# A change to a kernel

A Trainium2 kernel in raw Bass. Each change is traced through the code before it is run; then its result is given, and at the end why.

## The inputs

From the reference program:

~~~python
kernel_name = 'mk_hybrid_d1_jaxref_r8_9cba43'
~~~

The reference program's inputs, by name, type and shape:

~~~text
L0_attn_a_x: float32 [32, 256, 128]
L0_attn_a_Wq: float32 [128, 128]
L0_attn_a_Wk: float32 [128, 128]
L0_attn_a_Wv: float32 [128, 128]
L0_attn_a_Walpha: float32 [128, 16]
L0_attn_a_Wbeta: float32 [128, 16]
L0_attn_a_A_log: float32 [16]
L0_attn_a_dt_bias: float32 [16]
L0_attn_a_Wgate: float32 [128, 128]
L0_attn_a_Wout: float32 [128, 128]
L0_attn_a_rms_w: float32 [8]
L0_attn_b_W_qkv: float32 [128, 384]
L0_attn_b_W_q_lsr: float32 [16, 8, 32]
L0_attn_b_W_k_lsr: float32 [16, 8, 32]
L0_attn_b_lsr_core: float32 [16, 32]
L0_attn_b_W_o: float32 [128, 128]
L0_ffn_Wg: float32 [128, 8]
L0_ffn_W1: float32 [8, 128, 512]
L0_ffn_b1: float32 [8, 512]
L0_ffn_W2: float32 [8, 512, 128]
L0_ffn_b2: float32 [8, 128]
~~~

## The kernel

This version passes the check below. Parts that the changes do not touch are left out, as marked.

~~~python
import math
from contextlib import ExitStack
import concourse.bass as bass
from concourse import mybir
F32 = mybir.dt.float32
F16 = mybir.dt.float16
BF16 = mybir.dt.bfloat16
ALU = mybir.AluOpType
ACT = mybir.ActivationFunctionType
AX_X = mybir.AxisListType.X
P = 128
E = 128
H = 16
D = E // H
B = 32
T = 256
HG = 4
HL = H // HG
TC = 16
NC = T // TC
Q = 4
W = TC * B
SD = HL * D * D
LN_EPS = 1e-5
# ... lines 25 to 47 stand in the diff
    def __init__(self, nc):
        self.nc, self.stack, self.all = nc, ExitStack(), []
    def get(self, name):
        self.all.append(self.stack.enter_context(self.nc.semaphore(name)))
# ... lines 52 to 59 left out
def setup_masks(nc, ctx, ident, head_ones):
    masks = ctx.enter_context(nc.semaphore("masks"))
    with nc.Block() as block:
        @block.gpsimd
        def _(pool):
            pool.memset(ident[:, :], 0.0).then_inc(masks, 1)
            pool.memset(head_ones[:, :], 1.0).then_inc(masks, 1)
# ... lines 67 to 75 left out
def scan(nc, ctx, A, ident, head_ones, bank, folding, raw):
    with ExitStack() as tmp:
        def sb(name, shape, dt=F32):
            return tmp.enter_context(nc.sbuf_tensor(name, shape, dt))
        def sem(name):
            return ctx.enter_context(nc.semaphore(name))
        ps_t, ps_k, ps_q, ps_d, ps_a, ps_g, ps_n, ps_o = bank
        eps_ln = sb("eps_ln", [P, 1])
        eps_rms = sb("eps_rms", [P, 1])
        one = sb("one", [P, 1])
        floor, minus_floor = sb("floor", [P, 1]), sb("minus_floor", [P, 1])
        wout_rms = sb("wout_rms", [P, E])
        k_bias = sb("k_bias", [P, 1])
# ... lines 89 to 95 stand in the diff
        xres = [sb(f"xres{p}", [P, Q, E]) for p in range(2)]
        x1 = [sb(f"x1_{p}", [P, Q, E]) for p in range(2)]
# ... lines 98 to 117 stand in the diff
        decayed = sb("decayed", [P, SD])
        sq = sb("sq", [P, TC, SD])
        osq = sb("osq", [P, W])
        olog, orinv, ounit, oE, og = (sb(n, [P, W]) for n in ("olog", "orinv", "ounit", "oE", "og"))
        consts = sem("consts")
        weights = sem("weights")
        per_head = sem("per_head")
        out_weights = sem("out_weights")
        neg_a_exp = sem("neg_a_exp")
# ... lines 127 to 132 stand in the diff
        centered = sem("centered")
        prep_dve, post_dve, prep_act, post_act, prep_pe, post_pe, prep_pool, post_pool = (
            sem(n) for n in ("prep_dve", "post_dve", "prep_act", "post_act", "prep_pe", "post_pe",
                             "prep_pool", "post_pool"))
# ... lines 137 to 140 left out
        sq_ready = sem("sq_ready")
        def prep_at(names, c, name):
            return c * len(names) + names.index(name) + 1
# ... lines 144 to 150 left out
        def ahead(i, p):
            if isinstance(i, int) and i == NC // 2 - 1 and p:
                return None
            return (i, 1) if p == 0 else (i + 1, 0)
# ... lines 155 to 158 left out
        xc = A["x"].rearrange("b (c q l) e -> c l b q e", q=Q, l=4)
# ... lines 160 to 162 left out
        def _(sp):
            def load(i, p):
                c = 2 * i + p
                wait(sp, prep_pe, prep_at(PREP_PE, c - 2, "xT") if not (isinstance(c, int) and c < 2) else 0)
                for l in range(4):
                    sp.dma_start(xin[p][32 * l:32 * l + 32, :, :], xc[c, l]).then_inc(x_in[p], 16)
            def load_res(i, p):
                c = 2 * i + p
                wait(sp, post_pe, prep_at(POST_PE, c - 2, "out") if not (isinstance(c, int) and c < 2) else 0)
                for l in range(4):
                    sp.dma_start(xres[p][32 * l:32 * l + 32, :, :], xc[c, l]).then_inc(x_res[p], 16)
            def store(i, p):
                c = 2 * i + p
                sp.wait_ge(post_act, prep_at(POST_ACT, c, "x1"))
# ... lines 177 to 186 stand in the diff
            sp.dma_start(wout[:, :], A["Wout"]).then_inc(out_weights, 16)
            for hh in range(H):
                sp.dma_start(rmsw[D * hh:D * hh + D, :], A["rms_w"].rearrange("(p o) -> p o", o=1)).then_inc(out_weights, 16)
            def chunk(i, p):
                if i + 1 < NC // 2:
                    load(i + 1, p)
                if not (isinstance(i, int) and i == NC // 2 - 1 and p == 1):
# ... lines 194 to 204 left out
        @block.gpsimd
        def _(pool):
            pool.memset(wab[:, :], 0.0).then_inc(consts, 1)
            pool.memset(eps_ln[:, :], LN_EPS).then_inc(consts, 1)
# ... lines 209 to 214 stand in the diff
            pool.memset(floor[:, :], 1e-24 * float(2 ** LOG_SHIFT)).then_inc(consts, 1)
            pool.memset(minus_floor[:, :], -1e-24).then_inc(consts, 1)
            folding.constants(pool)
            def prep(name, i, p):
                c = 2 * i + p
                g = nc.gpsimd
                if name == "gate":
                    pool.wait_ge(prep_act, prep_at(PREP_ACT, c, "gate_rows"))
# ... lines 223 to 237 stand in the diff
                                          kS[p][:, :].rearrange("p (th i) -> p th i", i=D),
                                          mab[p][:, :, :].rearrange("p t h -> p (t h)").unsqueeze(2)
                                          .to_broadcast([P, TC * HL, D]), ALU.mult)
                ins.then_inc(prep_pool, 1)
            def post(name, i, p):
                c = 2 * i + p
                if name == "o_unit":
                    pool.wait_ge(post_act, prep_at(POST_ACT, c, "o_rinv"))
                    ins = nc.gpsimd.tensor_tensor(ounit[:, :], oE[:, :], orinv[:, :], ALU.mult)
                else:
                    pool.wait_ge(post_pool, prep_at(POST_POOL, c, "o_unit"))
                    if not (isinstance(c, int) and c == 0):
                        pool.wait_ge(post_pe, prep_at(POST_PE, c - 1, "out"))
                    ins = nc.gpsimd.tensor_tensor(og[:, :], ounit[:, :], gE[p][:, :], ALU.mult)
                ins.then_inc(post_pool, 1)
            for name in PREP_POOL:
                prep(name, 0, 0)
            def chunk(i, p):
                c = 2 * i + p
# ... lines 257 to 263 stand in the diff
                    nc.gpsimd.tensor_tensor(
                        sq[:, t, :].rearrange("p (h i j) -> p h i j", h=HL, i=D),
                        states[:, t, :].rearrange("p (h i j) -> p h i j", h=HL, i=D),
                        qb.to_broadcast([P, HL, D, D]), ALU.mult).then_inc(sq_ready, 1)
# ... lines 268 to 279 left out
        def _(pe):
            def turn(i, p):
                c = 2 * i + p
                pe.wait_ge(x_in[p], 64 * (i + 1))
                if c > 0:
                    pe.wait_ge(prep_dve, prep_at(PREP, c - 1, "ab_scan"))
                for q in range(Q):
                    ins = nc.tensor.transpose(ps_t[:, P * q:P * q + P], xin[p][:, q, :], ident[:, :])
                ins.then_inc(prep_pe, 1)
            def center_and_square(i, p):
                c = 2 * i + p
# ... lines 291 to 297 stand in the diff
                nc.tensor.matmul(ps_q[:, :], mean_ones[:, :], xsq[:, :], start=True, stop=True).then_inc(prep_pe, 1)
            def prep(i, p):
# ... lines 300 to 324 stand in the diff
                if n == 0 and behind(i, p):
                    pe.wait_ge(post_dve, c)
                pe.wait_ge(sq_ready, c * TC + (n + 1) * w)
                sv = sq[:, n * w:(n + 1) * w, :].rearrange("p t (hi j) -> p (t hi) j", j=D)
# ... lines 329 to 332 left out
            def o_norm(i, p):
                c = 2 * i + p
                pe.wait_ge(post_act, prep_at(POST_ACT, c, "o_sq"))
                nc.tensor.matmul(ps_o[:, :], head_ones[:, :], osq[:, :], start=True, stop=True).then_inc(post_pe, 1)
            def out_proj(i, p):
                c = 2 * i + p
                pe.wait_ge(post_pool, prep_at(POST_POOL, c, "o_gated"))
                pe.wait_ge(post_act, prep_at(POST_ACT, c, "o_log"))
# ... lines 341 to 344 left out
                    ins = nc.tensor.matmul(ps_o[:, P * q:P * q + P], og[:, P * q:P * q + P], wout_rms[:, :],
                                           start=False, stop=(q == Q - 1))
                ins.then_inc(post_pe, 1)
# ... lines 348 to 356 stand in the diff
                if ahead(i, p):
                    center_and_square(*ahead(i, p))
                if behind(i, p):
                    o_sum(*behind(i, p), OQ - 1)
                if ahead(i, p):
                    prep(*ahead(i, p))
                if behind(i, p):
                    bi, bp = behind(i, p)
                    if not (isinstance(i, int) and i == 0):
# ... lines 366 to 374 stand in the diff
                    out_proj(*behind(i, p))
                o_sum(i, p, 2)
                if i + 1 < NC // 2:
# ... lines 378 to 381 left out
            pe.wait_ge(post_act, prep_at(POST_ACT, NC - 2, "x1"))
# ... lines 383 to 385 left out
            out_proj(NC // 2 - 1, 1)
        @block.scalar
        def _(act):
# ... lines 389 to 404 stand in the diff
                elif name == "x_sq":
                    need(prep_pe, PREP_PE, "xc")
                    ins = nc.scalar.activation(xsq[:, :], ps_k[:, :], ACT.Square)
                elif name == "x_log":
                    need(prep_pe, PREP_PE, "var")
                    ins = nc.scalar.activation(xlog[:, :], ps_q[:, :], ACT.Ln, bias=eps_ln[:, :])
                elif name == "x_rinv":
                    need(prep_act, PREP_ACT, "x_log")
# ... lines 413 to 422 left out
                elif name == "gate_exp":
                    need(prep_act, PREP_ACT, "gate_abs")
                    ins = nc.scalar.activation(gexp[:, :], gabs[:, :], ACT.Exp, scale=-1.0)
                elif name == "gate_ln":
                    need(prep_act, PREP_ACT, "gate_exp")
                    ins = nc.scalar.activation(gln[:, :], gexp[:, :], ACT.Ln, bias=one[:, :])
                elif name == "gate_sig":
                    need(prep_dve, PREP, "gate_log")
                    if not (isinstance(c, int) and c == 0):
                        act.wait_ge(prep_pool, prep_at(PREP_POOL, c - 1, "gate"))
# ... lines 433 to 457 stand in the diff
                ins.then_inc(prep_act, 1)
            def post(name, i, p):
                c = 2 * i + p
                if name == "o_sq":
                    act.wait_ge(post_dve, prep_at(POST, c, "o_rows"))
                    ins = nc.scalar.activation(osq[:, :], oE[:, :], ACT.Square)
                elif name == "o_log":
                    act.wait_ge(post_pe, prep_at(POST_PE, c, "o_norm"))
                    ins = nc.scalar.activation(olog[:, :], ps_o[:, :], ACT.Ln, scale=1.0 / D, bias=eps_rms[:, :])
                elif name == "x1":
                    act.wait_ge(post_pe, prep_at(POST_PE, c, "out"))
# ... lines 469 to 471 left out
                else:
                    act.wait_ge(post_act, prep_at(POST_ACT, c, "o_log"))
# ... lines 474 to 477 left out
            def chunk(i, p):
                c = 2 * i + p
                for t in range(TC):
                    wait(act, state_ready, c * TC + t)
                    if t == 0:
                        act.wait_ge(prep_act, prep_at(PREP_ACT, c, "alpha"))
# ... lines 484 to 492 left out
                    if ahead(i, p):
                        for name in PREP_ACT:
                            if PREP_ACT_STEP[name] == t:
                                prep(name, *ahead(i, p))
            run_chunks(act, chunk)
            for name in POST_ACT:
# ... lines 499 to 505 stand in the diff
                def need(what):
                    dve.wait_ge(prep_dve, prep_at(PREP, c, what))
                def act_did(what):
                    dve.wait_ge(prep_act, prep_at(PREP_ACT, c, what))
                def pe_did(what):
                    dve.wait_ge(prep_pe, prep_at(PREP_PE, c, what))
                aview = aS[:, :].rearrange("p (t r) -> p t r", t=TC)
                def hl(x):
                    return x.unsqueeze(1).to_broadcast([P, TC, HL])
                v = nc.vector
                if name == "xn":
                    act_did("x_rinv")
                    ins = v.tensor_tensor(xn[:, :], ps_k[:, :], xrinv[:, :], ALU.mult)
                elif name == "v_scan":
                    pe_did("v")
                    ins = v.transpose(vS[:, :], ps_n[:, :])
# ... lines 522 to 550 stand in the diff
                elif name == "beta_den":
                    act_did("beta_exp")
                    ins = v.tensor_scalar(eb1[:, :, :], eb[:, :, :], -1.0, -1.0, ALU.mult, ALU.add)
                elif name == "minus_beta":
# ... lines 555 to 561 stand in the diff
                elif name == "u_rec":
                    need("u_plus_2")
                    ins = v.reciprocal(urec[:, :, :], u2[:, :, :])
                elif name == "s":
                    need("u_rec")
                    ins = v.tensor_tensor(s1[:, :, :], u[:, :, :], urec[:, :, :], ALU.mult)
                elif name == "s2":
# ... lines 569 to 581 left out
                elif name == "dt":
                    need("log1p")
                    ins = v.scalar_tensor_tensor(dtt[:, :, :], poly[:, :, :], 2.0, zp[:, :, :], ALU.mult, ALU.add)
                elif name == "decay_log":
                    need("dt")
                    ins = v.tensor_tensor(dlog[:, :, :], dtt[:, :, :], hl(neg_a[:, :]), ALU.mult)
                ins.then_inc(prep_dve, 1)
            def post(name, i, p):
                c = 2 * i + p
# ... lines 591 to 602 stand in the diff
            nc.vector.tensor_scalar(wout_rms[:, :], wout[:, :], rmsw[:, 0:1], None, ALU.mult).then_inc(wout_ready, 1)
            LINKS = 3
            def chunk(i, p):
                c = 2 * i + p
# ... lines 607 to 616 left out
                for t in range(TC):
# ... lines 618 to 623 left out
                    wait(dve, state_ready, c * TC + t)
                    if t == 0:
                        dve.wait_ge(prep_pool, prep_at(PREP_POOL, c, "k_scaled"))
                    v.tensor_tensor(prod[p][:, t, :, 0:D].rearrange("p (h i) j -> p h i j", h=HL), hij(prev),
                                    kabS[p][:, 32 * t:32 * t + 32].rearrange("p (h j) -> p h j", h=HL).unsqueeze(2)
                                    .to_broadcast([P, HL, D, D]), ALU.mult).then_inc(chain, 1)
                    side(4 * t)
                    dve.wait_ge(chain, base + 1)
                    v.tensor_reduce(delta, prod[p][:, t, :, :], AX_X, ALU.add).then_inc(chain, 1)
                    side(4 * t + 1)
                    dve.wait_ge(chain, base + 2)
                    v.tensor_tensor(hij(outer),
                                    delta.rearrange("p (h i) -> p h i", h=HL).unsqueeze(3)
                                    .to_broadcast([P, HL, D, D]), kt, ALU.mult).then_inc(chain, 1)
                    side(4 * t + 2)
                    dve.wait_ge(chain, base + 3)
                    dve.wait_ge(decay_ready, c * TC + t + 1)
                    if behind(i, p) and t % (TC // OQ) == 0:
                        dve.wait_ge(sq_ready, (c - 1) * TC + t + TC // OQ)
                    v.tensor_tensor(states[:, t, :], decayed[:, :], outer, ALU.add).then_inc(state_ready, 1)
# ... lines 644 to 651 left out
FC = F // P
NT = B * T // P
BS = 256
# ... lines 655 to 658 left out
TQ = 8
# ... lines 660 to 662 left out
SPLIT = 8.0
HSPLIT = 4.0
class Experts:
    def __init__(self, sb, sem):
        self.w1 = [sb(f"w1_{n}", [P, NX, FC, P], F16) for n in "hl"]
        self.w2 = [sb(f"w2_{n}", [P, NX, FC, P], F16) for n in "hl"]
# ... lines 669 to 677 left out
        self.before = sb("before", [P, P], F16)
# ... lines 679 to 689 left out
        self.A = A
# ... lines 691 to 696 left out
def setup_experts(nc, ctx, sb, open_block, A, X, early, ident, bank):
    def sem(name):
        return ctx.enter_context(nc.semaphore(name))
# ... lines 700 to 704 left out
        sem(n) for n in ("small_in", "b2_in", "high", "low", "masked", "iotas", "copied", "turned"))
    block = open_block()
    @block.sync
    def _(sp):
        sp.dma_start(X.wgate[:, :], A["Wg"]).then_inc(small_in, 16)
        sp.dma_start(biases[:, :], A["b1"].rearrange("e (c p) -> (e c) p", c=FC)).then_inc(small_in, 16)
        sp.dma_start(X.b2[:, :, :].rearrange("p e d -> p (e d)"),
                     A["b2"].rearrange("e d -> (e d)").partition_broadcast(P)).then_inc(b2_in, 16)
# ... lines 713 to 734 left out
    def _(act):
        for k, w in enumerate((X.w1, X.w2)):
            act.wait_ge(raw_in[k], 16)
            nc.scalar.activation(w[0][:, :, :, :].rearrange("p e c d -> p (e c d)"),
                                 raw[k][:, :, :].rearrange("p e f -> p (e f)"), ACT.Copy,
                                 scale=2.0 ** SPLIT).then_inc(high, 1)
# ... lines 741 to 769 left out
def ffn(nc, ctx, A, X, ident, bank, name, src, dst=None, early=None):
    with ExitStack() as tmp:
        def sb(n, shape, dt=F32):
            return tmp.enter_context(nc.sbuf_tensor(f"{name}_{n}", shape, dt))
        def sem(n):
            return own.get(f"{name}_{n}")
        own = Semaphores(nc)
        x_all = sb("x_all", [P, NT, E])
        xn = [sb(f"xn{p}", [P, Q, E]) for p in range(2)]
# ... lines 779 to 782 left out
        xT = [sb(f"xT{p}", [P, W]) for p in range(2)]
# ... lines 784 to 805 left out
        hh, hl = ([sb(f"{n}{p}", [P, FC, BS], F16) for p in range(2)] for n in ("hh", "hl"))
# ... lines 807 to 820 left out
        fetched, before = X.fetched, 32 * (NB // AHEAD) * X.calls
# ... lines 822 to 912 left out
        def _(pe):
# ... lines 914 to 938 left out
            nc.tensor.matmul(bank[3][:, :], X.before[:, :], mk, start=True, stop=True).then_inc(sums, 1)
            nc.tensor.matmul(bank[4][:, :], X.all16[:, :], mk, start=True, stop=True).then_inc(sums, 1)
# ... lines 941 to 1001 left out
        def _(act):
            nc.scalar.preload_act_table_set("natural_log_exp_and_others")
            act.wait_ge(eps_set, 2)
            def norm(i, p):
                g = 2 * i + p
                act.wait_ge(aggr, g + 1)
                nc.scalar.activation(lnv[p][:, :], mv[p][:, :, 1], ACT.Ln, bias=eps[:, :]).then_inc(rstd_s, 1)
                act.wait_ge(rstd_s, 2 * g + 1)
                nc.scalar.activation(rstd[p][:, :], lnv[p][:, :], ACT.Exp, scale=-0.5).then_inc(rstd_s, 1)
            def copy(i, p):
# ... lines 1012 to 1015 left out
                nc.scalar.activation(xT[p][:, :], bank[6 * p][:, :], ACT.Copy).then_inc(xTr, 1)
                act.wait_ge(xnr, g + 1)
                nc.scalar.dma_start(normt[g], xn[p][:, :, :]).then_inc(xn_kept[p], 16)
# ... lines 1019 to 1025 left out
            nc.scalar.activation(ex[:, :], d[:, :], ACT.Exp).then_inc(ex_s, 1)
            def is_tile(u):
                if u >= OH:
                    act.wait_ge(counted, u - OH + 1)
                for q in ACT_TILES:
                    t = u * TQ + q
                    ins = nc.scalar.activation(isa[u % OH][:, q, 1, :], X.slot_tile[:, :], ACT.Abs,
                                               scale=X.nth[:, t:t + 1], bias=minus_tile[:, t:t + 1])
                ins.then_inc(far, 1)
                act.wait_ge(far, u + 1)
                for q in ACT_TILES:
                    t = u * TQ + q
                    ins = nc.scalar.activation(isa[u % OH][:, q, 0, :], isa[u % OH][:, q, 1, :], ACT.Relu,
                                               scale=-1.0, bias=X.nth[:, t:t + 1])
# ... lines 1040 to 1042 left out
            def rows(i, p):
# ... lines 1044 to 1048 left out
                nc.scalar.activation(isa[u % OH][:, :, 1, :], isa[u % OH][:, :, 0, :], ACT.Copy, scale=X.row[:, :]).then_inc(rowed, 1)
# ... lines 1050 to 1058 left out
            def relu(i, p, e):
# ... lines 1060 to 1062 left out
                for c in range(FC):
                    act.wait_ge(h_ps, FC * j + c // 2 * 2 + 2)
                    nc.scalar.activation(h32[b][:, c, :], bank[2 + 2 * b + c // 2][:, BS * (c % 2):BS * (c % 2) + BS],
                                         ACT.Relu, bias=X.b1[:, bass.ds(e, 1), c],
                                         scale=2.0 ** (HSPLIT - SPLIT)).then_inc(h_relu, 1)
# ... lines 1068 to 1085 left out
        def _(dve):
# ... lines 1087 to 1148 left out
            dve.wait_ge(sums, 2)
# ... lines 1150 to 1174 left out
            def onehot(i, p):
# ... lines 1176 to 1178 left out
                for q in range(TQ):
                    at = bass.ds(u * TQ + q, 1)
# ... lines 1181 to 1227 left out
            def rows(i, p, e):
# ... lines 1229 to 1232 left out
                v.scalar_tensor_tensor(ys[p][:, :, :], bank[6 + b][:, 0:BS].rearrange("p (r d) -> p r d", d=P),
                                       2.0 ** (-HSPLIT - SPLIT), X.b2[:, bass.ds(e, 1), :].to_broadcast([P, BR, P]),
                                       ALU.mult, ALU.add).then_inc(ys_s, 1)
# ... lines 1236 to 1263 left out
TB = T // P
# ... lines 1265 to 1270 left out
        self.wq = [sb(f"wq_{n}", [P, HG, P], F16) for n in "hl"]
        self.wk = [sb(f"wk_{n}", [P, HG, P], F16) for n in "hl"]
        self.wv = [sb(f"wv_{n}", [P, P], F16) for n in "hl"]
# ... lines 1274 to 1276 left out
        self.k_bias = sb("k_const", [P, 1])
# ... lines 1278 to 1281 left out
class Folding:
    def __init__(self, nc, ctx, tmp, A, X, ident, head_ones, bank):
        def sb(name, shape, dt=F32):
            return tmp.enter_context(nc.sbuf_tensor(name, shape, dt, side="right"))
        def sem(name):
            return ctx.enter_context(nc.semaphore(name))
        self.nc, self.A, self.X, self.ident, self.head_ones = nc, A, X, ident, head_ones
# ... lines 1289 to 1292 left out
        self.core = sb("core", [P, DL])
# ... lines 1294 to 1305 left out
    def loads(self, sp):
        A = self.A
# ... lines 1308 to 1311 left out
        for h in range(H):
            sp.dma_start(self.core[D * h:D * h + D, :], A["core"][h, :].partition_broadcast(D)).then_inc(self.loaded, 16)
# ... lines 1314 to 1362 left out
    def queries(self, dve):
# ... lines 1364 to 1373 left out
        v.tensor_tensor(self.fold[:, :], self.ps_core[:, 0:P], self.head_ones[:, :], ALU.mult).then_inc(self.folded, 1)
# ... lines 1375 to 1408 left out
def attention(nc, ctx, A, X, experts, ident, bank, src, mid, dst):
    with ExitStack() as tmp:
        def sb(n, shape, dt=F32):
            return tmp.enter_context(nc.sbuf_tensor(f"att_{n}", shape, dt))
        def sem(n):
            return own.get(f"att_{n}")
# ... lines 1415 to 1423 left out
        xn = sb("xn", [P, TB, E])
# ... lines 1425 to 1457 left out
        def at(names, b, name):
# ... lines 1459 to 1489 left out
        def _(sp):
# ... lines 1491 to 1497 left out
            def load_res(i, p):
                b = NBUF * i + p
                if not under(b, 2):
                    sp.wait_ge(tail_dve, at(TAIL_DVE, b - 2, "out"))
# ... lines 1502 to 1513 left out
            def place(i, p, n):
                b = NBUF * i + p
                sp.wait_ge(maxi_dve, at(MAXI, b, f"rows{n}"))
# ... lines 1517 to 1519 left out
            def store(i, p):
                b = NBUF * i + p
                sp.wait_ge(tail_dve, at(TAIL_DVE, b, "out"))
# ... lines 1523 to 1605 left out
        def _(pe):
            mm = nc.tensor.matmul
            def front(i, p):
                b = NBUF * i + p
                xn_written(pe, b)
                if not under(b, 2):
                    pe.wait_ge(maxi_dve, at(MAXI, b - 2, "rows0"))
# ... lines 1613 to 1615 left out
            def proj(name, i, p):
# ... lines 1617 to 1621 left out
                elif name == "q23":
                    if not under(b, 2):
                        pe.wait_ge(maxi_dve, at(MAXI, b - 2, "rows1"))
# ... lines 1625 to 1638 left out
            def s_pass(i, p, h):
# ... lines 1640 to 1649 left out
                mm(ps[:, P:3 * P].rearrange("p (a n) -> p a n", a=2), X.identb[:, :],
                   X.mask_ts[:, :].unsqueeze(1).to_broadcast([P, 2, P]), start=False, stop=True).then_inc(s_ps, 1)
            def turn_max(i, p, n):
                b = NBUF * i + p
                maxima_split(pe, b, n)
                if n == 0:
# ... lines 1656 to 1659 left out
                    else:
                        pe.wait_ge(tail_dve, at(TAIL_DVE, b - 2, "out"))
                elif later(i, p, 1):
                    pe.wait_ge(proj_dve, proj_at(b + 1, "v"))
                else:
                    pe.wait_ge(maxi_dve, at(MAXI, b - 1, "rows1"))
# ... lines 1666 to 1686 left out
            def pv(i, p, h):
                b = NBUF * i + p
                pe.wait_ge(low_done, b * H + h + 1)
                if h == 0:
                    pe.wait_ge(proj_dve, proj_at(b, "v"))
                    if not under(b, 2):
                        pe.wait_ge(tail_dve, at(TAIL_DVE, b - 2, "yn"))
# ... lines 1694 to 1700 left out
            def tail_turn(i, p):
                b = NBUF * i + p
                pe.wait_ge(tail_dve, at(TAIL_DVE, b, "yn"))
                if later(i, p, 3):
                    pe.wait_ge(proj_dve, proj_at(b + 3, "q01"))
                elif later(i, p, 1):
                    pe.wait_ge(maxi_dve, at(MAXI, b + 1, "rows0"))
                else:
                    pe.wait_ge(tail_dve, at(TAIL_DVE, b - 1, "out"))
# ... lines 1710 to 1759 left out
        def _(act):
# ... lines 1761 to 1763 left out
            def front(name, i, p):
# ... lines 1765 to 1768 left out
                elif name == "rstd":
                    act.wait_ge(front_act, at(FRONT_ACT, b, "rstd_log"))
# ... lines 1771 to 1792 left out
            def exps(i, p, h):
# ... lines 1794 to 1797 left out
                a(p32[:, h % RP, :], ps_st[h % 2][:, 0:SW], ACT.Exp, scale=2.0 ** (-2 * AS)).then_inc(exp_done, 1)
                if not (under(b, 1) and h < RP):
                    act.wait_ge(pv_done, b * H + h - RP + 1)
                a(ph[:, h % RP, :], ps_st[h % 2][:, 0:SW], ACT.Exp, scale=2.0 ** (-2 * AS)).then_inc(high_done, 1)
# ... lines 1802 to 2002 left out
def build(nc, A):
    with ExitStack() as ctx:
        def sb(name, shape, dt=F32):
            return ctx.enter_context(nc.sbuf_tensor(name, shape, dt))
        def sem(name):
            return ctx.enter_context(nc.semaphore(name))
        bank = [ctx.enter_context(nc.psum_tensor(f"bank{k}", [P, 512], F32)) for k in range(8)]
        ident = sb("ident", [P, P])
        head_ones = sb("head_ones", [P, P])
# ... lines 2012 to 2028 left out
def kernel(**inputs):
# ... lines 2030 to 2033 left out
    arrays, A = {}, {}
    for name, long_name in INPUTS.items():
        a = np.ascontiguousarray(inputs[long_name])
        arrays[f"in_{name}"] = a
        A[name] = nc.dram_tensor(f"in_{name}", a.shape, mybir.dt.from_np(a.dtype), kind="ExternalInput").ap()
    for name in ("x1", "x2", "x3"):
        A[name] = nc.dram_tensor(name, (B, T, E), F32).ap()
    A["normed"] = nc.dram_tensor("normed", (B * T, E), F32).ap()
    A["slots"] = nc.dram_tensor("slots", (NS, E), F32).ap()
    A["out"] = nc.dram_tensor("out", (B, T, E), F32, kind="ExternalOutput").ap()
# ... lines 2044 to 2046 left out
~~~

## The check

Each version is built for the chip and then run in the instruction-level simulator with its race detector on. The run must end, and the outputs must be finite and agree with the reference within bounds. A version can fail by a data race, a semaphore race, a deadlock, NaN or inf, wrong values, a read of memory that it has not written, or a refusal by the build. The simulator fills memory that was never written with NaN and refuses most reads of bytes that still belong to an earlier tile. The race detector takes semaphore waits and drains, with what follows from them, as order. Queue order serves between TensorE's matmuls and transposes, except in the row-tile case below; on another engine it does not order a compute instruction's write after an earlier compute instruction's read, whatever the distance. It also counts as data races, when nothing orders them, two engines on one PSUM bank and 32-partition quadrant, reads included; two matmuls from different row tiles of one tiling mode into one bank and quadrant; and two Pool instructions in which different Q7 cores both read or both write the same 16 partitions, the cores being counted from each operand's start partition. A wait on an engine's compute instruction covers its earlier compute instructions. Most reads of SBUF or PSUM bytes last written under another tensor's name are refused, padding included.

## Change 1, to the kernel above

~~~diff
--- before.py
+++ after.py
@@ -25,23 +25,21 @@
 RMS_EPS = 1e-6
 LOG_SHIFT = 20
 PREP_SLOT = dict(
-    xn=16,
-    ab_scan=24, z=25, minus_z=26, minus_abs_z=27, z_pos=29, v_scan=28, u_plus_2=33, u_rec=34, beta_den=35, minus_beta=36,
-    s=37, s2=38, h15=39, h13=41, h11=42, h9=43, k_unit=44, h7=45, h5=46, h3=47, k_scan=48, log1p=49, dt=50,
-    decay_log=51, gate_log=52, q_unit=56, q_scan=60)
+    xn=16, v_scan=22, k_scan=24, q_scan=28, ab_scan=32, z_pos=33, u_plus_2=36, u_rec=37, beta_den=38, minus_beta=39,
+    s=40, s2=41, h15=42, h13=43, h11=44, h9=45, h7=46, h5=47, h3=48, log1p=49, dt=50, decay_log=51, gate_log=52)
 PREP = sorted(PREP_SLOT, key=PREP_SLOT.get)
 POST = ["o_rows"]
 POST_SLOT = dict(o_rows=20)
-PREP_ACT_STEP = dict(xT=0, x_sq=1, x_log=2, x_rinv=3, k_sq=5, q_sq=6, u=7, beta_exp=7, k_relu=8, k_log=9, k_rinv=10,
-                     gate_abs=10, gate_exp=11, q_relu=11, gate_ln=12, q_log=12, q_rinv=13, alpha=13, gate_sig=14, gate_rows=15)
+PREP_ACT_STEP = dict(xT=0, x_sq=1, x_log=2, x_rinv=3, k_sq=5, q_sq=6, z_abs=8, u=8, beta_exp=8, n_relu=9, n_log=9,
+                     k_rinv=9, q_rinv=9, gate_abs=10, gate_exp=11, gate_ln=12, alpha=13, gate_sig=14, gate_rows=15)
 PREP_ACT = list(PREP_ACT_STEP)
 POST_ACT_STEP = dict(o_sq=5, o_log=8, o_rinv=9, x1=14)
 POST_ACT = list(POST_ACT_STEP)
-PREP_POOL_STEP = dict(beta_v=11, minus_alpha_beta=14, k_scaled=14, gate=15)
+PREP_POOL_STEP = dict(beta_k=11, beta_kk=11, beta_v=12, q_scaled=13, minus_alpha_beta=14, k_scaled=14, gate=15)
 PREP_POOL = list(PREP_POOL_STEP)
 POST_POOL_STEP = dict(o_unit=9, o_gated=10)
 POST_POOL = list(POST_POOL_STEP)
-PREP_PE = ["xT", "xc", "var", "ab", "v", "k", "q", "g", "k_norm", "q_norm"]
+PREP_PE = ["xT", "xc", "var", "v", "k", "q", "ab", "g"]
 POST_PE = ["o_norm", "out"]
 OQ = 4
 class Semaphores:
@@ -89,7 +87,10 @@
         q_bias = sb("q_bias", [P, 1])
         wk, wq, wv, wg, wab, wout = (sb(n, [P, E]) for n in ("wk", "wq", "wv", "wg", "wab", "wout"))
         rmsw = sb("rmsw", [P, 1])
-        dt_bias = sb("dt_bias", [P, HL])
+        dt_row = sb("dt_row", [1, P])
+        ones_row = sb("ones_row", [1, W])
+        pick_k = sb("pick_k", [P, P])
+        pick_q = sb("pick_q", [P, P])
         a_log = sb("a_log", [P, HL])
         neg_a = sb("neg_a", [P, HL])
         xin = [sb(f"xin{p}", [P, Q, E]) for p in range(2)]
@@ -98,20 +99,21 @@
         center = sb("center", [P, P])
         mean_ones = sb("mean_ones", [P, P])
         xT, xsq, xlog, xrinv, xn = (sb(n, [P, W]) for n in ("xT", "xsq", "xlog", "xrinv", "xn"))
-        ksq, qsq, klog, qlog, krinv, qrinv, kE, qE, aS = (
-            sb(n, [P, W]) for n in ("ksq", "qsq", "klog", "qlog", "krinv", "qrinv", "kE", "qE", "aS"))
+        ksq, qsq, aS, qR = (sb(n, [P, W]) for n in ("ksq", "qsq", "aS", "qR"))
+        sums, slog = (sb(n, [P, TC, 2 * HL]) for n in ("sums", "slog"))
+        krinv, qrinv, bk, bkk = (sb(n, [P, TC, HL]) for n in ("krinv", "qrinv", "bk", "bkk"))
         vS = sb("vS", [P, W])
         kS, qS, gE = ([sb(f"{n}{p}", [P, W]) for p in range(2)] for n in ("kS", "qS", "gE"))
         gabs, gexp, gln, glog, gsig, gR = (sb(n, [P, W]) for n in ("gabs", "gexp", "gln", "glog", "gsig", "gR"))
         kabS = [sb(f"kabS{p}", [P, W]) for p in range(2)]
-        (z, nab, u, u2, s1, s2, zp, dlog, eb, eb1, mbeta) = (
-            sb(n, [P, TC, HL]) for n in ("z", "nab", "u", "u2", "s1", "s2", "zp", "dlog", "eb", "eb1", "mbeta"))
+        (zabs, u, u2, s1, s2, zp, dlog, eb, eb1, mbeta) = (
+            sb(n, [P, TC, HL]) for n in ("zabs", "u", "u2", "s1", "s2", "zp", "dlog", "eb", "eb1", "mbeta"))
         def held(at):
             return ps_d[:, at:at + TC * HL].rearrange("p (t h) -> p t h", h=HL)
         delta = ps_d[:, 0:HL * D]
         outer = ps_d[:, HL * D:HL * D + SD]
         poly, polyb, urec = (held(HL * D + SD + n * TC * HL) for n in range(3))
-        nz, dtt = urec, polyb
+        dtt = polyb
         alpha, mab = ([sb(f"{n}{p}", [P, TC, HL]) for p in range(2)] for n in ("alpha", "mab"))
         states = sb("states", [P, TC, SD])
         prod = [sb(f"prod{p}", [P, TC, HL * D, D + 1]) for p in range(2)]
@@ -127,6 +129,7 @@
         neg_a_ready = sem("neg_a_ready")
         wout_ready = sem("wout_ready")
         wv_negated = sem("wv_negated")
+        picked = sem("picked")
         x_in = [sem(f"x_in{p}") for p in range(2)]
         x_res = [sem(f"x_res{p}") for p in range(2)]
         x1_out = [sem(f"x1_out{p}") for p in range(2)]
@@ -177,10 +180,12 @@
                 for l in range(4):
                     sp.dma_start(x1c[c, l], x1[p][32 * l:32 * l + 32, :, :]).then_inc(x1_out[p], 16)
             load(0, 0)
-            sp.wait_ge(consts, 1)
+            sp.wait_ge(consts, 14)
             wabv = wab[:, :].rearrange("p (g r) -> p g r", g=HG)
             sp.dma_start(wabv[:, :, 0:HL], A["Walpha"].rearrange("e (g r) -> e g r", g=HG)).then_inc(weights, 16)
             sp.dma_start(wabv[:, :, HL:2 * HL], A["Wbeta"].rearrange("e (g r) -> e g r", g=HG)).then_inc(weights, 16)
+            sp.dma_start(dt_row[0:1, :].rearrange("o (g r) -> o g r", g=HG)[:, :, 0:HL],
+                         A["dt_bias"].rearrange("(o g h) -> o g h", o=1, g=HG)).then_inc(weights, 16)
             for dst, src in ((wk, "Wk"), (wq, "Wq"), (wv, "Wv"), (wg, "Wgate")):
                 sp.dma_start(dst[:, :], A[src]).then_inc(weights, 16)
             load(0, 1)
@@ -209,6 +214,10 @@
             pool.memset(mean_ones[:, :], 1.0 / E).then_inc(consts, 1)
             pool.memset(eps_rms[:, :], RMS_EPS).then_inc(consts, 1)
             pool.memset(one[:, :], 1.0).then_inc(consts, 1)
+            pool.memset(dt_row[:, :], 0.0).then_inc(consts, 1)
+            pool.memset(ones_row[:, :], 1.0).then_inc(consts, 1)
+            pool.memset(pick_k[:, :], 0.0).then_inc(consts, 1)
+            pool.memset(pick_q[:, :], 0.0).then_inc(consts, 1)
             pool.memset(k_bias[:, :], 0.5 * LOG_SHIFT * math.log(2.0)).then_inc(consts, 1)
             pool.memset(q_bias[:, :], 0.5 * LOG_SHIFT * math.log(2.0) - 0.5 * math.log(D)).then_inc(consts, 1)
             pool.memset(states[:, TC - 1, :], 0.0).then_inc(consts, 1)
@@ -223,15 +232,29 @@
                     if not (isinstance(c, int) and c < 2):
                         pool.wait_ge(post_pool, prep_at(POST_POOL, c - 2, "o_gated"))
                     ins = g.tensor_tensor(gE[p][:, :], gR[:, :], gsig[:, :], ALU.mult)
+                elif name == "beta_k":
+                    pool.wait_ge(prep_dve, prep_at(PREP, c, "minus_beta"))
+                    pool.wait_ge(prep_act, prep_at(PREP_ACT, c, "q_rinv"))
+                    ins = g.tensor_tensor(bk[:, :, :], mbeta[:, :, :], krinv[:, :, :], ALU.mult)
+                elif name == "beta_kk":
+                    pool.wait_ge(prep_pool, prep_at(PREP_POOL, c, "beta_k"))
+                    ins = g.tensor_tensor(bkk[:, :, :], bk[:, :, :], krinv[:, :, :], ALU.mult)
+                elif name == "q_scaled":
+                    pool.wait_ge(prep_dve, prep_at(PREP, c, "q_scan"))
+                    ins = g.tensor_tensor(qS[p][:, :].rearrange("p (th i) -> p th i", i=D),
+                                          qR[:, :].rearrange("p (th i) -> p th i", i=D),
+                                          qrinv[:, :, :].rearrange("p t h -> p (t h)").unsqueeze(2)
+                                          .to_broadcast([P, TC * HL, D]), ALU.mult)
                 elif name == "beta_v":
-                    pool.wait_ge(prep_dve, prep_at(PREP, c, "minus_beta"))
+                    pool.wait_ge(prep_pool, prep_at(PREP_POOL, c, "beta_k"))
                     ins = g.tensor_tensor(prod[p][:, :, :, D].rearrange("p t (h i) -> p (t h) i", i=D),
                                           vS[:, :].rearrange("p (th i) -> p th i", i=D),
-                                          mbeta[:, :, :].rearrange("p t h -> p (t h)").unsqueeze(2)
+                                          bk[:, :, :].rearrange("p t h -> p (t h)").unsqueeze(2)
                                           .to_broadcast([P, TC * HL, D]), ALU.mult)
                 elif name == "minus_alpha_beta":
                     pool.wait_ge(prep_act, prep_at(PREP_ACT, c, "alpha"))
-                    ins = g.tensor_tensor(mab[p][:, :, :], alpha[p][:, :, :], mbeta[:, :, :], ALU.mult)
+                    pool.wait_ge(prep_pool, prep_at(PREP_POOL, c, "beta_kk"))
+                    ins = g.tensor_tensor(mab[p][:, :, :], alpha[p][:, :, :], bkk[:, :, :], ALU.mult)
                 else:
                     pool.wait_ge(prep_pool, prep_at(PREP_POOL, c, "minus_alpha_beta"))
                     ins = g.tensor_tensor(kabS[p][:, :].rearrange("p (th i) -> p th i", i=D),
@@ -257,7 +280,7 @@
                 for t in range(TC):
                     pool.wait_ge(state_ready, c * TC + t + 1)
                     if t == 0:
-                        pool.wait_ge(prep_dve, prep_at(PREP, c, "q_scan"))
+                        pool.wait_ge(prep_pool, prep_at(PREP_POOL, c, "q_scaled"))
                     if t % (TC // OQ) == 0 and behind(i, p):
                         pool.wait_ge(o_sums, OQ * (c - 1) + t // (TC // OQ) + 1)
                     qb = qS[p][:, 32 * t:32 * t + 32].rearrange("p (h j) -> p h j", h=HL).unsqueeze(2)
@@ -291,7 +314,7 @@
                 if c == 0:
                     pe.wait_ge(centered, 1)
                 else:
-                    pe.wait_ge(prep_dve, prep_at(PREP, c - 1, "q_unit"))
+                    pe.wait_ge(prep_dve, prep_at(PREP, c - 1, "q_scan"))
                 pe.wait_ge(prep_act, prep_at(PREP_ACT, c, "xT"))
                 nc.tensor.matmul(ps_k[:, :], center[:, :], xT[:, :], start=True, stop=True).then_inc(prep_pe, 1)
                 pe.wait_ge(prep_act, prep_at(PREP_ACT, c, "x_sq"))
@@ -300,25 +323,22 @@
                 c = 2 * i + p
                 pe.wait_ge(prep_dve, prep_at(PREP, c, "xn"))
                 if isinstance(c, int) and c == 0:
-                    pe.wait_ge(weights, 16 * 6)
-                nc.tensor.matmul(ps_t[:, :], wab[:, :], xn[:, :], start=True, stop=True).then_inc(prep_pe, 1)
-                if c == 0:
+                    pe.wait_ge(weights, 16 * 7)
                     pe.wait_ge(wv_negated, 1)
-                else:
-                    pe.wait_ge(prep_act, prep_at(PREP_ACT, c - 1, "q_relu"))
                 for w, ps in ((wv, ps_n), (wk, ps_k), (wq, ps_q)):
                     nc.tensor.matmul(ps[:, :], w[:, :], xn[:, :], start=True, stop=True).then_inc(prep_pe, 1)
             def gates(i, p):
                 nc.tensor.matmul(ps_g[:, :], wg[:, :], xn[:, :], start=True, stop=True).then_inc(prep_pe, 1)
-            def k_norm(i, p):
+            def decays_and_norms(i, p):
                 c = 2 * i + p
+                if c == 0:
+                    pe.wait_ge(picked, 2)
+                nc.tensor.matmul(ps_t[:, :], wab[:, :], xn[:, :], start=True, stop=False)
+                nc.tensor.matmul(ps_t[:, :], dt_row[:, :], ones_row[:, :], start=False, stop=False)
                 pe.wait_ge(prep_act, prep_at(PREP_ACT, c, "k_sq"))
-                pe.wait_ge(prep_dve, prep_at(PREP, c, "v_scan"))
-                nc.tensor.matmul(ps_n[:, :], head_ones[:, :], ksq[:, :], start=True, stop=True).then_inc(prep_pe, 1)
-            def q_norm(i, p):
-                c = 2 * i + p
-                pe.wait_ge(prep_act, prep_at(PREP_ACT, c, "k_relu"))
-                nc.tensor.matmul(ps_n[:, :], head_ones[:, :], qsq[:, :], start=True, stop=True).then_inc(prep_pe, 1)
+                nc.tensor.matmul(ps_t[:, :], pick_k[:, :], ksq[:, :], start=False, stop=False)
+                pe.wait_ge(prep_act, prep_at(PREP_ACT, c, "q_sq"))
+                nc.tensor.matmul(ps_t[:, :], pick_q[:, :], qsq[:, :], start=False, stop=True).then_inc(prep_pe, 1)
             def o_sum(i, p, n):
                 c = 2 * i + p
                 w = TC // OQ
@@ -348,9 +368,8 @@
             turn(0, 0)
             center_and_square(0, 0)
             prep(0, 0)
+            decays_and_norms(0, 0)
             gates(0, 0)
-            k_norm(0, 0)
-            q_norm(0, 0)
             turn(0, 1)
             pe.wait_ge(wout_ready, 1)
             def chunk(i, p):
@@ -366,9 +385,8 @@
                         pe.wait_ge(post_act, prep_at(POST_ACT, 2 * bi + bp - 1, "x1"))
                     o_norm(bi, bp)
                 if ahead(i, p):
+                    decays_and_norms(*ahead(i, p))
                     gates(*ahead(i, p))
-                    k_norm(*ahead(i, p))
-                    q_norm(*ahead(i, p))
                 o_sum(i, p, 0)
                 o_sum(i, p, 1)
                 if behind(i, p):
@@ -389,16 +407,15 @@
             for g in range(HG):
                 nc.scalar.dma_start(a_log[32 * g:32 * g + 32, :],
                                     A["A_log"][HL * g:HL * g + HL].partition_broadcast(32)).then_inc(per_head, 16)
-                nc.scalar.dma_start(dt_bias[32 * g:32 * g + 32, :],
-                                    A["dt_bias"][HL * g:HL * g + HL].partition_broadcast(32)).then_inc(per_head, 16)
-            act.wait_ge(consts, 10)
+            act.wait_ge(consts, 14)
             nc.scalar.preload_act_table_set("natural_log_exp_and_others")
-            act.wait_ge(per_head, 16 * 2 * HG)
+            act.wait_ge(per_head, 16 * HG)
             nc.scalar.activation(neg_a[:, :], a_log[:, :], ACT.Exp).then_inc(neg_a_exp, 1)
             def prep(name, i, p):
                 c = 2 * i + p
                 def need(s, names, what):
                     act.wait_ge(s, prep_at(names, c, what))
+                aview = aS[:, :].rearrange("p (t r) -> p t r", t=TC)
                 if name == "xT":
                     need(prep_pe, PREP_PE, "xT")
                     ins = nc.scalar.activation(xT[:, :], ps_t[:, :], ACT.Copy)
@@ -433,25 +450,25 @@
                     ins = nc.scalar.activation(gsig[:, :], glog[:, :], ACT.Exp)
                 elif name == "gate_rows":
                     ins = nc.scalar.activation(gR[:, :], ps_g[:, :], ACT.Copy)
-                elif name in ("k_relu", "q_relu"):
-                    need(prep_pe, PREP_PE, name[0] + "_norm")
-                    dst = ksq if name[0] == "k" else qsq
-                    ins = nc.scalar.activation(dst[:, :], ps_n[:, :], ACT.Relu, bias=minus_floor[:, :])
-                elif name in ("k_log", "q_log"):
-                    need(prep_act, PREP_ACT, name[0] + "_relu")
-                    src, dst = (ksq, klog) if name[0] == "k" else (qsq, qlog)
-                    ins = nc.scalar.activation(dst[:, :], src[:, :], ACT.Ln, scale=float(2 ** LOG_SHIFT), bias=floor[:, :])
+                elif name == "n_relu":
+                    need(prep_dve, PREP, "ab_scan")
+                    ins = nc.scalar.activation(sums[:, :, :], aview[:, :, 2 * HL:4 * HL], ACT.Relu, bias=minus_floor[:, :])
+                elif name == "n_log":
+                    need(prep_act, PREP_ACT, "n_relu")
+                    ins = nc.scalar.activation(slog[:, :, :], sums[:, :, :], ACT.Ln, scale=float(2 ** LOG_SHIFT), bias=floor[:, :])
                 elif name in ("k_rinv", "q_rinv"):
-                    need(prep_act, PREP_ACT, name[0] + "_log")
-                    src, dst, bias = (klog, krinv, k_bias) if name[0] == "k" else (qlog, qrinv, q_bias)
-                    ins = nc.scalar.activation(dst[:, :], src[:, :], ACT.Exp, scale=-0.5, bias=bias[:, :])
+                    need(prep_act, PREP_ACT, "n_log")
+                    at, dst, bias = (0, krinv, k_bias) if name[0] == "k" else (HL, qrinv, q_bias)
+                    ins = nc.scalar.activation(dst[:, :, :], slog[:, :, at:at + HL], ACT.Exp, scale=-0.5, bias=bias[:, :])
+                elif name == "z_abs":
+                    need(prep_dve, PREP, "ab_scan")
+                    ins = nc.scalar.activation(zabs[:, :, :], aview[:, :, 0:HL], ACT.Abs)
                 elif name == "u":
-                    need(prep_dve, PREP, "minus_abs_z")
-                    ins = nc.scalar.activation(u[:, :, :], nab[:, :, :], ACT.Exp)
+                    need(prep_act, PREP_ACT, "z_abs")
+                    ins = nc.scalar.activation(u[:, :, :], zabs[:, :, :], ACT.Exp, scale=-1.0)
                 elif name == "beta_exp":
                     need(prep_dve, PREP, "ab_scan")
-                    zb = aS[:, :].rearrange("p (t r) -> p t r", t=TC)[:, :, HL:2 * HL]
-                    ins = nc.scalar.activation(eb[:, :, :], zb, ACT.Exp, scale=-1.0)
+                    ins = nc.scalar.activation(eb[:, :, :], aview[:, :, HL:2 * HL], ACT.Exp, scale=-1.0)
                 elif name == "alpha":
                     need(prep_dve, PREP, "decay_log")
                     ins = nc.scalar.activation(alpha[p][:, :, :], dlog[:, :, :], ACT.Exp)
@@ -499,7 +516,11 @@
                 post(name, NC // 2 - 1, 1)
         @block.vector
         def _(dve):
-            dve.wait_ge(consts, 10)
+            dve.wait_ge(consts, 14)
+            for n, pick in enumerate((pick_k, pick_q)):
+                at = 2 * HL + n * HL
+                nc.vector.tensor_copy(pick[:, :].rearrange("p (g r) -> p g r", g=HG)[:, :, at:at + HL],
+                                      head_ones[:, :].rearrange("p (g h d) -> p g h d", g=HG, h=HL)[:, :, :, 0]).then_inc(picked, 1)
             nc.vector.tensor_scalar(center[:, :], ident[:, :], -1.0 / E, None, ALU.add).then_inc(centered, 1)
             def prep(name, i, p):
                 c = 2 * i + p
@@ -522,29 +543,12 @@
                 elif name == "ab_scan":
                     pe_did("ab")
                     ins = v.transpose(aS[:, :], ps_t[:, :])
-                elif name == "z":
-                    need("ab_scan")
-                    ins = v.tensor_tensor(z[:, :, :], aview[:, :, 0:HL], hl(dt_bias[:, :]), ALU.add)
-                elif name == "minus_z":
-                    need("z")
-                    ins = v.tensor_scalar(nz[:, :, :], z[:, :, :], -1.0, None, ALU.mult)
-                elif name == "minus_abs_z":
-                    need("minus_z")
-                    ins = v.tensor_tensor(nab[:, :, :], z[:, :, :], nz[:, :, :], ALU.min)
-                elif name == "k_unit":
-                    act_did("k_rinv")
-                    ins = v.tensor_tensor(kE[:, :], ps_k[:, :], krinv[:, :], ALU.mult)
                 elif name == "k_scan":
-                    need("k_unit")
-                    ins = v.transpose(kS[p][:, :], kE[:, :])
-                elif name == "q_unit":
-                    act_did("q_rinv")
-                    ins = v.tensor_tensor(qE[:, :], ps_q[:, :], qrinv[:, :], ALU.mult)
+                    act_did("k_sq")
+                    ins = v.transpose(kS[p][:, :], ps_k[:, :])
                 elif name == "q_scan":
-                    need("q_unit")
-                    if not (isinstance(c, int) and c < 2):
-                        dve.wait_ge(sq_ready, (c - 1) * TC)
-                    ins = v.transpose(qS[p][:, :], qE[:, :])
+                    act_did("q_sq")
+                    ins = v.transpose(qR[:, :], ps_q[:, :])
                 elif name == "gate_log":
                     act_did("gate_ln")
                     ins = v.scalar_tensor_tensor(glog[:, :], ps_g[:, :], 0.0, gln[:, :], ALU.min, ALU.subtract)
@@ -555,7 +559,8 @@
                     need("beta_den")
                     ins = v.reciprocal(mbeta[:, :, :], eb1[:, :, :])
                 elif name == "z_pos":
-                    ins = v.tensor_scalar(zp[:, :, :], z[:, :, :], 0.0, None, ALU.max)
+                    need("ab_scan")
+                    ins = v.tensor_scalar(zp[:, :, :], aview[:, :, 0:HL], 0.0, None, ALU.max)
                 elif name == "u_plus_2":
                     act_did("u")
                     ins = v.tensor_scalar(u2[:, :, :], u[:, :, :], 2.0, None, ALU.add)
@@ -591,12 +596,12 @@
                 dve.wait_ge(o_sums, OQ * (c + 1))
                 nc.vector.transpose(oE[:, :], ps_a[:, :]).then_inc(post_dve, 1)
             for name in PREP:
-                if name == "ab_scan":
-                    dve.wait_ge(per_head, 16 * 2 * HG)
+                if name == "v_scan":
+                    dve.wait_ge(per_head, 16 * HG)
                     dve.wait_ge(neg_a_exp, 1)
                     nc.vector.tensor_scalar(neg_a[:, :], neg_a[:, :], -1.0, None, ALU.mult).then_inc(neg_a_ready, 1)
                     dve.wait_ge(neg_a_ready, 1)
-                    dve.wait_ge(weights, 16 * 6)
+                    dve.wait_ge(weights, 16 * 7)
                     nc.vector.tensor_scalar(wv[:, :], wv[:, :], -1.0, None, ALU.mult).then_inc(wv_negated, 1)
                 prep(name, 0, 0)
             dve.wait_ge(out_weights, 16 * (1 + H))
~~~

### Trace

1. The hunks in the diff's order.
 - Schedule tables: PREP loses z, minus_z, minus_abs_z, k_unit and q_unit; the scans move to slots 22, 24, 28 and 32. PREP_ACT gains z_abs and the joint n_relu and n_log; PREP_POOL gains beta_k, beta_kk and q_scaled; PREP_PE becomes xT, xc, var, v, k, q, ab, g.
 - Buffers: dt_row, ones_row, pick_k, pick_q, qR, sums, slog, bk, bkk and zabs are added; krinv and qrinv shrink to [P,16,4]; dt_bias, klog, qlog, kE, qE, z, nab and nz go. Semaphore `picked` is added.
 - SP: consts wait 1 to 14, one more weights DMA. Pool: four more memsets, new prep operations, sq waits on `q_scaled`.
 - PE: `center_and_square` waits on q_scan; `decays_and_norms` makes four matmuls into ps_t; k_norm and q_norm go.
 - ACT: per_head 16*HG; norms read from aS. DVE: the pick copies, raw k and q transposes, constants for weights and per_head.

2. Counts. The consts memsets are wab, eps_ln, mean_ones, eps_rms, one, dt_row, ones_row, pick_k, pick_q, k_bias, q_bias, states, floor, minus_floor: 14, matching every changed wait. The weights DMAs are Walpha, Wbeta, dt_bias and four matrices: 7, so 112. The per_head DMAs are four a_log loads: 64. PE increments per chunk: turn 1, xc and var 2, v, k, q 3, ab 1, g 1, eight for eight names and in list order. Pool has seven names, each with one `ins.then_inc(prep_pool, 1)`.

3. First writers of the new operands. `dt_row` is zeroed by Pool, then SP waits consts 14 and writes 16 entries; PE waits weights 112, which follows both. `ones_row` is covered by the same path. `pick_k` is zeroed by Pool, DVE waits consts 14, copies [P,4,4], and PE waits `picked` 2. The copy's source shape (g, h, d=0) is [P,4,4], equal to the target. SBUF shrinks: six 2048-byte tiles go or shrink against about 8 KiB added.

4. Are the four ps_t matmuls legal as one group? `start=True` is on the first, each output is [128,512] fp32, one bank. The one-row matmul has K=1, lhsT [1,128] and rhs [1,512], starting at partition 0. Could it count as a different row tile? The rule concerns different row tiles of one tiling mode. The other three use all 128 rows, and no second small row tile writes this bank. The clash the rule names needs two, so it is not met; how the builder labels K=1 remains a small uncertainty.

5. Arithmetic of the layout. pick_k column 32g+8+h is one on the eight rows of head 4g+h, so ps_t row 32g+8+h holds that head's sum of squares. After the 32x32 transposes it stands at aS[32g+b, 32t+8+h], beside alpha at r=0..3 and beta at 4..7. `aview[:, :, 2 * HL:4 * HL]` reads k then q. Rows 16 to 31 get zeros from wab and both picks, so nothing unwritten is read.

6. Algebra with raw k. With r = krinv, bk is -beta*r, and wv is negated, so the D column is beta*r*v. mab is -alpha*beta*r*r, so the delta is r*(beta*v - alpha*beta*S*(r*k)). The outer product with raw k puts the remaining r on k: the normalised update. q gets qrinv in q_scaled. The bias of z enters by dt_row, and u is exp(-|z|).

7. PSUM banks. ps_k: xc(c+1) waits on q_scan(c), a DVE instruction after k_scan(c), which itself waited on k_sq(c). The k matmul waits on xn(c+1), after x_sq. k_scan waits on k_sq, so ACT and DVE do not read ps_k together; q_scan waits on q_sq likewise. ps_n: the q_relu wait is gone; v(c+1) waits on xn(c+1), and a DVE wait covers v_scan(c). ps_t: the first ab matmul follows PE's wait on ACT's xT, and `turn` waits on the preceding ab_scan. ps_g is ordered as before by xT and xn waits.

8. Does Pool overwrite qS[p] while its own earlier sq instructions read it? The reads of chunk c-1 use the same p as q_scaled(c+1), and DVE's sq_ready wait in q_scan was removed. At slot 28 DVE's own `sq_ready` waits in the chunk have asked for only eight of those reads. However q_scaled runs at Pool step 13, in chunk c. DVE at t=12 does `dve.wait_ge(sq_ready, (c - 1) * TC + t + TC // OQ)`, 16 reads, before states t=12; Pool's `pool.wait_ge(state_ready, c * TC + t + 1)` at t=13 asks for 14, past that. Taking chunk 1: q_scaled(2) writes qS[0], and state_ready 30 follows sq_ready 16. The middle chunk has the same offsets, and the last chunk has no ahead prep. Ordered.

9. Single-buffered tiles shared between engines. qR, vS, krinv, qrinv, bk and bkk are last read by Pool prep(c) no later than k_scaled(c). DVE waits `prep_at(PREP_POOL, c, "k_scaled")` at t=0 of chunk c, which covers its v_scan and q_scan writes. ACT at step 9 holds state_ready c*16+9, after that DVE wait; Pool at step 11 does too. So ACT's rewrites and Pool's own rewrites are ordered.
 aS is read by n_relu, z_abs and beta_exp, all before q_rinv, which beta_k awaits before k_scaled; z_pos is covered by DVE's later `need("u_plus_2")`. sums is ordered by the need of n_log, slog through beta_k, and zabs through u_plus_2. ksq is rewritten after the k(c+1) wait, which covers ab(c).

10. Reads after writes on Pool. beta_kk and beta_v wait on beta_k, mab on beta_kk, k_scaled on mab. beta_v's vS was covered by the minus_beta wait at beta_k (slot 39 after 22). q_scaled has its q_scan wait, and qrinv came with the q_rinv wait. sq waits on q_scaled. All these operands start at partition 0, so the Trainium skill's warning about consecutive Pool instructions on different cores' partitions finds no mismatch here.

11. Could the new slots block? In a middle chunk: x_rinv at ACT step 3, xn at slot 16 (t=4), PE v, k, q, k_sq at step 5, v_scan at 22, k_scan at 24 (t=6), q_sq at step 6, q_scan at 28 (t=7), ab after o_norm (o_sq step 5), ab_scan at 32 (t=8), ACT z_abs and u at step 8, u_plus_2 at 36 (t=9). ACT's z_abs, u and beta_exp at step 8 wait, outside ACT, only for DVE slot 32, and DVE then needs the decay of t=9, which follows. In the prologue wv is negated before v_scan, ahead of PE's need, and pick copies precede every prep. No cycle. Lines 569 to 581 are left out; the printed slots keep s, s2, h15 to h3 and log1p in order.

12. Weighing. No fault was found. The riskiest new access is Pool's write of qS[p], closed by the state_ready wait at step 13 behind DVE's sq_ready wait at t=12; the K=1 matmul is the remaining uncertainty. The forecast is that the version passes.

Verdict before the run: it passes the check (chance of passing: 83 in 100).

### Result

The version passed the check. It also gave the right result on a Trainium2 chip.

## Why change 1 passed

A near version failed with a data race:

~~~text
PsumBankConflict: PSUM bank conflict (core 0): Activation READ(bank1) and the earlier DVE READ(bank1) both use PSUM bank 1, partitions 0-31, and nothing orders them: the earlier instruction is DVE instruction #8 and engine Activation is only synchronized with DVE instructions through #6.
Prior Instruction I-4530 : DVE StreamTranspose wait:S[prep_pe]>=5 out=[dt.float32@kS0_set:[[512, 128], [1, 512]]] in=[dt.float32@bank1_set:[[512, 128], [1, 512]]]  update:S[prep_dve]++1
[cut]
~~~

From that version to this one:

~~~diff
--- before.py
+++ after.py
@@ -545,8 +545,8 @@
                     ins = v.transpose(aS[:, :], ps_t[:, :])
                 elif name == "k_scan":
-                    pe_did("k")
+                    act_did("k_sq")
                     ins = v.transpose(kS[p][:, :], ps_k[:, :])
                 elif name == "q_scan":
-                    pe_did("q")
+                    act_did("q_sq")
                     ins = v.transpose(qR[:, :], ps_q[:, :])
                 elif name == "gate_log":
~~~

The place easiest to break is the new raw read of `ps_k`. Before the change DVE read it in `k_unit` after `act_did("k_rinv")`, which follows `k_sq` in ACT's order. Now `v.transpose(kS[p][:, :], ps_k[:, :])` wants the same bank as ACT's square, and both need the k matmul's result.

The near version shows this: its transpose has `wait:S[prep_pe]>=5`, the k entry of PREP_PE, and is a DVE read of bank1 unordered with an Activation read of bank1. ACT's instruction is cut from the message; it is likely `k_sq`, whose line is left out. The numbers agree: two pick copies, center, xn, neg_a and the wv negation make DVE #6, which ACT follows through `wv_negated` and PE; `v_scan` is #7 and `k_scan` #8.

`act_did("k_sq")` orders ACT's read first, and `act_did("q_sq")` does the same for `ps_q`. PE's next write into `ps_k` waits on `q_scan`, later on DVE. The deciding rule, that two engines may not touch one bank and quadrant unordered, reads included, is in the message; the Trainium skill's PSUM page says ScalarE and VectorE reads collide on silicon too.

The trace in hindsight. The forecast was right. Step 7 decided it: "k_scan waits on k_sq, so ACT and DVE do not read ps_k together". It relied on the left-out `k_sq` line, and step 8 on left-out Pool lines for where prep runs.

Step 11 is false in "DVE then needs the decay of t=9": slot 32 lies in t=8, and DVE's next wait on a decay, `decay_ready, c * TC + t + 1`, is for count c*16+9, the decay of t=8. The no-cycle finding stands.

Step 12 named the `qS[p]` write as riskiest; the near run broke at the `ps_k` read that step 7 had closed. The pass settles step 4's doubt about the K=1 matmul.

To carry over. When a change lets a second engine read a PSUM bank directly, check that this read is ordered against the other engine's read, for example by a wait on that read or on later compute of that engine, and not only after the matmul that filled the bank, since two reads of one bank and quadrant also collide.
